# A change to a kernel

A Trainium2 kernel in raw Bass for eight cores. Each change is traced through the code before it is run; then its result is given, and at the end why.

## The inputs

The reference program's inputs, by name, type and shape, before any split over the cores:

~~~text
L0_attn_x: float32 [4, 4096, 2048]
L0_attn_Wq: float32 [2048, 2048]
L0_attn_bq: float32 [2048]
L0_attn_Wk: float32 [2048, 2048]
L0_attn_bk: float32 [2048]
L0_attn_Wv: float32 [2048, 2048]
L0_attn_bv: float32 [2048]
L0_attn_Wo: float32 [2048, 2048]
L0_attn_bo: float32 [2048]
L0_ffn_ln_w: float32 [2048]
L0_ffn_ln_b: float32 [2048]
L0_ffn_W1: float32 [8192, 2048]
L0_ffn_b1: float32 [8192]
L0_ffn_W2: float32 [2048, 8192]
L0_ffn_b2: float32 [2048]
~~~

## The kernel

This version passes the check below. Parts that the changes do not touch are left out, as marked.

~~~python
import math
import numpy as np
import concourse.bass as bass
import concourse.mybir as mybir
F32 = mybir.dt.float32
BF16 = mybir.dt.bfloat16
I32 = mybir.dt.int32
I16 = mybir.dt.int16
I8 = mybir.dt.int8
AF = mybir.ActivationFunctionType
ALU = mybir.AluOpType
AX = mybir.AxisListType
B, S, E, H, D = 4, 4096, 2048, 16, 128
F1 = 8192
T = 2048
KT = E // 128
INVSQ = 1.0 / math.sqrt(D)
EPS = 1e-5
QCLAMP = 2.0 ** -40
EXPMASK = 0x7F800000
INVBASE = 254 << 23
EXPMASK16 = 0x7F80
INVBASE16 = 254 << 7
MAGIC = 12582912.0
RSQ_SEED = 0x5F3759DF
SQ_SEED = 0x1FBD1DF5
GUARD = 1.06
UNITS = ([("V", 0, 0), ("V", 1, 0), ("K", 0, 0), ("Q", 0, 0), ("V", 2, 0), ("K", 1, 0), ("Q", 1, 0),
          ("K", 2, 0), ("Q", 2, 0), ("K", 3, 0), ("Q", 3, 0), ("V", 3, 0)]
         + [("V", 0, 1), ("K", 0, 1), ("K", 1, 1), ("V", 1, 1), ("K", 2, 1), ("K", 3, 1), ("V", 2, 1), ("V", 3, 1)])
PERIODS = [(0, 0), (0, 1), (1, 0), (1, 1), (0, 2), (1, 2), (0, 3), (1, 3)]
for _u in range(2, len(UNITS)):
    PERIODS += [(_u, b) for b in (range(4) if UNITS[_u][2] == 0 else range(4, 8))]
NP_ = len(PERIODS)
NE = 4 * NP_
USLOT = [0, 1, 2] + [k % 2 for k in range(len(UNITS) - 3)]
UUSE = [sum(1 for w in range(u) if USLOT[w] == USLOT[u]) for u in range(len(UNITS))]
ULAST = [max(p for p in range(NP_) if PERIODS[p][0] == u) for u in range(len(UNITS))]
NQ = 128
def period_of(kind, g, b):
    u = UNITS.index((kind, g, 0 if b < 4 else 1))
    return PERIODS.index((u, b))
def pe_order():
    first = [[p for p, (u, b) in enumerate(PERIODS) if u == w] for w in range(len(UNITS))]
    slots = [(first[1][b], s) for b in (0, 1) for s in (1, 3)]
    slots += [(first[u][2], s) for u in (0, 1) for s in (1, 3)]
    slots += [(first[u][b], 3) for u in (2, 3) for b in (1, 3)]
    slots += [(p, 3) for p in first[4]]
    slots += [(p, 3) for p in first[11]]
    slots += [(first[12][0], 3), (first[12][1], 2), (first[12][2], 0), (first[12][2], 3)]
    tiles = {x: 8 + k for k, x in enumerate(slots)}
    due = None
    yield ("T", 0)
    for p, (u, b) in enumerate(PERIODS):
        for s in range(4):
            if 4 * p + s + 1 < 8:
                yield ("T", 4 * p + s + 1)
            yield ("E", 4 * p + s)
            if s == 1 and due is not None:
                yield ("N", due)
                due = None
            if (p, s) in tiles:
                yield ("T", tiles[p, s])
        if UNITS[u][0] != "V":
            due = p
ORDER = list(pe_order())
QAFTER = {}
def _spread():
    slack, done = 0.0, 0
    first = 4 * ULAST[2] + 3
    for n, (what, i) in enumerate(ORDER):
        if what == "E":
            slack += 3.5 - (0.0 if UNITS[PERIODS[i // 4][0]][0] == "V" else 2.4)
            if i < first:
                slack = 0.0
        elif what == "T":
            slack -= 5.0
        elif what == "N":
            slack -= 0.7
        if slack >= 9.3:
            QAFTER[n] = 1
            done += 1
            slack -= 9.3
    return done
QA = _spread()
NC_, ND_ = 8, (8, 5, 5)
NB_ = NQ - QA - NC_ - sum(ND_)
QB = QA + NB_
assert QB % 2 == 0 and QB >= 64
CRING = [0, 1, 2, 3, 4, 5, 7]
RING = [1, 2, 3, 4, 5, 7, 0, 6]
VW = 130
XSLOT = [i % 4 if i < 16 else i % 2 for i in range(32)]
XUSE = [sum(1 for w in range(i) if XSLOT[w] == XSLOT[i]) for i in range(32)]
XPREV = [max([w for w in range(i) if XSLOT[w] == XSLOT[i]], default=None) for i in range(32)]
XLOADS = {j: [i for i in range(32) if XPREV[i] is not None and XPREV[i] - 1 == j] for j in range(-1, 32)}
LASTQ = max(u for u in range(12) if UNITS[u][0] != "V")
def b_chunk(gq):
    return (gq + 1) * NB_ // 64 > gq * NB_ // 64
F1_ORDER = [("F1", 0, 0), ("F1", 0, 1), ("F1", 1, 0), ("F2", 0), ("F1", 1, 1), ("F1", 2, 0), ("F2", 1),
            ("F1", 2, 1), ("F1", 3, 0), ("F2", 2), ("F1", 3, 1), ("F2", 3)]
HALVES = [x[1:] for x in F1_ORDER if x[0] == "F1"]
F2_PARTS = [[(16 * t + e, a) for e in range(16) for a in range(2)] for t in range(3)]
F2_PARTS.append([(48 + 8 * g + e, a) for g in range(2) for a in range(2) for e in range(8)])
F2_SEQ = [x for part in F2_PARTS for x in part]
GSLOT = {(0, 0): 0, (0, 1): 1, (1, 0): 2, (1, 1): 0, (2, 0): 1, (2, 1): 2, (3, 0): 0, (3, 1): 1}
def build():
    nc = bass.Bass("TRN2", target_bir_lowering=False)
    sems = {}
    def sem(name):
        if name not in sems:
            sems[name] = nc.alloc_semaphore(name)
        return sems[name]
    def din(name, shape, dtype=F32):
        return nc.dram_tensor(name, shape, dtype, kind="ExternalInput").ap()
    xs = din("xs", [S, E])
    xT = din("xT", [KT, 128, T])
    wv_u = din("wv_u", [4, 128, KT * 512])
    wk_u = din("wk_u", [4, 128, KT * 512])
    wq_u = din("wq_u", [4, 128, KT * 512])
# ... lines 121 to 123 left out
    bqT = din("bqT", [128, H])
    bkT = din("bkT", [128, H])
# ... lines 126 to 134 left out
    outT = nc.dram_tensor("outT", [KT, 128, T], F32, kind="ExternalOutput").ap()
    def dtmp(name, shape, dtype):
        return nc.dram_tensor(name, shape, dtype, kind="Internal").ap()
    k_t = dtmp("k_t", [H, 128, S], BF16)
    q_t = dtmp("q_t", [H, 128, T], BF16)
# ... lines 140 to 148 left out
    def const(name, shape, dtype):
        size = int(np.prod(shape[1:])) * (2 if dtype in (BF16, I16) else 4)
        t = nc.alloc_sbuf_tensor_at(name, shape, dtype, offset=top[0])
        top[0] += (size + 31) // 32 * 32
        return t
    ident = const("ident", [128, 128], BF16)
    ones = const("ones", [128, 128], BF16)
# ... lines 156 to 175 left out
    KB = 1024
    def at(name, shape, dtype, kb):
        return nc.alloc_sbuf_tensor_at(name, shape, dtype, offset=R0 + int(kb * KB))
# ... lines 179 to 183 left out
    xb = [at("xb_a", [128, E], F32, 152), at("xb_b", [128, E], F32, 160),
          at("xb_c", [128, E], F32, 144), at("xb_d", [128, E], F32, 188.125)]
    xnb = at("xnb", [128, 2, E], BF16, 168)
    stage = at("stage", [128, 2, 4, 4 * VW], BF16, 176)
    sq = at("sq", [128, 4, 512], BF16, 184.125)
    t1 = at("t1", [128, 2, 512], F32, 188.125)
    t2 = at("t2", [128, 2, 512], F32, 192.125)
    nall = at("nall", [128, 4, 48], F32, 184.125)
    cosb = at("cosb", [128, T], BF16, 196.125)
    ssb = at("ssb", [128, T], BF16, 200.125)
    av = at("av", [128, H, T], BF16, 0)
    wos = [at("wo_a", [128, KT, 512], BF16, 64), at("wo_b", [128, KT, 512], BF16, 188)]
    kts = [at("kt_a", [128, S], BF16, 152), at("kt_b", [128, S], BF16, 80)]
    qts = [at("qt_a", [128, T], BF16, 160), at("qt_b", [128, T], BF16, 88)]
# ... lines 198 to 219 left out
    psum = nc.alloc_psum_tensor("psum", [128, 8, 512], F32)
    def bk(i):
        return psum[:, i, :]
    def av_part(s):
        return psum[:, 4 + 2 * s:6 + 2 * s, 0:2 * VW].rearrange("p b (j c) -> p b j c", c=VW)
    def at_part(s):
        return psum[:, 4 + 2 * s:6 + 2 * s, 384:512].bitcast(BF16)
    def ln_slot(i):
        return i if i < 16 else 16 + i % 2
    def tp_half(n):
        return psum[:, 5 + n % 2, :].bitcast(BF16)
    def v_evict_count(e):
        a = sum(1 for x in range(e + 1) if UNITS[PERIODS[x // 4][0]][0] == "V")
        return a, e + 1 - a
    EV = [v_evict_count(e) for e in range(NE)]
    def is_v(e):
        return UNITS[PERIODS[e // 4][0]][0] == "V"
    def wait_evicted(eng, e):
        if is_v(e):
            eng.wait_ge(sem("s_vev"), EV[e][0])
        else:
            eng.wait_ge(sem("v_rope"), EV[e][1])
    def wait_stored(eng, p):
        eng.wait_ge(sem(f"st_done{p % 2}"), 16 * (p // 2 + 1))
    NORMS = [i for what, i in ORDER if what == "N"]
    NCOL = {}
# ... lines 246 to 251 left out
    def bcast_mid(a2d, n, m):
        return bass.AP(a2d.tensor, a2d.offset, [a2d.ap[0], [0, n], [1, m]])
    def bcast_in(a2d, n, m):
        return bass.AP(a2d.tensor, a2d.offset, [a2d.ap[0], [1, n], [0, m]])
    def chunk_src(c):
        src = w1h if c < 64 else w2h
        c = c % 64
        return src[c // 2, :, (c % 2) * 2048:(c % 2 + 1) * 2048]
    NQK = sum(1 for e in range(NE) if not is_v(e))
    with nc.Block() as blk:
        @blk.gpsimd
        def _(g):
            g.memset(ones[:], 1.0).then_inc(sem("g_ones"), 1)
            g.dma_start(ident[:], eye).then_inc(sem("c_id"), 16)
            def load_unit(u):
                kind, grp, _ = UNITS[u]
                src = {"V": wv_u, "K": wk_u, "Q": wq_u}[kind]
                s = USLOT[u]
                for k4 in range(4):
                    done = sem("w_first") if u == 0 and k4 < 2 else sem(f"w_ld{s}")
                    g.dma_start(wsl[s][:, 4 * k4:4 * k4 + 4, :],
                                src[grp, :, k4 * 2048:(k4 + 1) * 2048]).then_inc(done, 16)
            load_unit(0)
            for dst, src, name in ((bq_s, bqT, "c_bq"), (bk_s, bkT, "c_bk"), (bv_s, bvT, "c_bv"),
                                   (bo_s, boT, "c_bo"), (b1_s, b1T, "c_b1"), (b2_s, b2T, "c_b2")):
                g.dma_start(dst[:], src).then_inc(sem(name), 16)
            g.wait_ge(sem("s_xn"), 4)
            load_unit(1)
            g.wait_ge(sem("s_xn"), 10)
            load_unit(2)
            g.dma_start(cosb[:], cosT[:, 0:T]).then_inc(sem("c_cos"), 16)
            g.dma_start(ssb[:], ssT[:, 0:T]).then_inc(sem("c_ss"), 16)
            def rope_sum(e, nr):
                p = e // 4
                g.wait_ge(sem("v_rope"), nr + 1)
                if e % 4 == 0 and p >= 2:
                    wait_stored(g, p - 2)
                g.tensor_tensor(stage[:, p % 2, e % 4, 0:512], t1[:, nr % 2, :], t2[:, nr % 2, :],
                                ALU.add).then_inc(sem("v_st"), 1)
            after = {}
            for u in range(3, len(UNITS)):
                prev = max(w for w in range(u) if USLOT[w] == USLOT[u])
                after.setdefault(4 * ULAST[prev] + 3, []).append(u)
            nr = 0
            for e in range(NE):
                if not is_v(e):
                    rope_sum(e, nr)
                    nr += 1
                for u in after.get(e, ()):
                    g.wait_ge(sem("t_e"), e + 1)
                    load_unit(u)
                if e == 4 * ULAST[LASTQ] + 3:
                    g.dma_start(cosb[:], cosT[:, T:S]).then_inc(sem("c_cos"), 16)
                    g.dma_start(ssb[:], ssT[:, T:S]).then_inc(sem("c_ss"), 16)
                if e == 4 * ULAST[18] - 1:
                    g.wait_ge(sem("v_nm"), len(NORMS))
# ... lines 308 to 313 left out
            def load_wo(wu):
                for k4 in range(4):
                    g.dma_start(wos[wu % 2][:, 4 * k4:4 * k4 + 4, :],
                                wo_u[wu, :, k4 * 2048:(k4 + 1) * 2048]).then_inc(sem(f"wo_ld{wu % 2}"), 16)
# ... lines 318 to 321 left out
            def load_q(c):
                if c >= NQ:
                    return
                g.dma_start(qin[:, c % 2, :], chunk_src(c)).then_inc(sem(f"q_ldp{c % 2}"), 16)
            def after_q(c):
                g.wait_ge(sem("v_q"), c + 1)
                if c % 2 == 1:
                    et, gg = divmod(c // 2 - 32, 2)
                    g.dma_start(w2q[et, :, gg * 4096:(gg + 1) * 4096],
                                qout2[:].rearrange("p a b -> p (a b)")).then_inc(sem("q_st2"), 16)
                load_q(c + 2)
# ... lines 333 to 364 left out
        def _(sy):
            def load_x(i):
                if XPREV[i] is not None:
                    sy.wait_ge(sem("s_xn"), XPREV[i] + 1)
                sy.dma_start(xb[XSLOT[i]][:], xs[i * 128:(i + 1) * 128, :]).then_inc(sem(f"x_ld{XSLOT[i]}"), 16)
            def load_q(c):
                if c >= QB + 2:
                    return
                if c < 2:
                    sy.wait_ge(sem("t_e"), 4 * ULAST[2] + 4)
                sy.dma_start(qin[:, c % 2, :], chunk_src(c)).then_inc(sem(f"q_ld{c % 2}"), 16)
# ... lines 376 to 389 left out
            def load_head(h):
                s = h % 2
                if h >= 2:
                    sy.wait_ge(sem("t_s"), 64 * (h - 1))
                grp = h // 4
                need = ([period_of("K", grp, b) for b in range(8)] + [period_of("Q", grp, b) for b in range(4)]
                        + [period_of("V", grp, b) for b in range(8)])
                for par in range(2):
                    wait_stored(sy, max(p for p in need if p % 2 == par))
                sy.dma_start(kts[s][:], k_t[h]).then_inc(sem(f"k_ld{s}"), 16)
                sy.dma_start(qts[s][:], q_t[h]).then_inc(sem(f"qh_ld{s}"), 16)
                if h >= 2:
                    sy.wait_ge(sem("t_p"), 64 * (h - 1))
                sy.dma_start(vhs[s][:].rearrange("p a b -> p (a b)"), v_h[h]).then_inc(sem(f"v_ld{s}"), 16)
            def load_head0():
                sy.wait_ge(sem("s_tp"), 64)
                load_head(0)
            load_x(0)
            load_x(1)
            sy.wait_ge(sem("w_first"), 32)
            for i in [2, 3] + XLOADS[-1]:
                load_x(i)
            c = 0
            for n, (what, i) in enumerate(ORDER):
                if what == "T":
                    for w in XLOADS[i]:
                        load_x(w)
                if what == "E" and i == 4 * ULAST[2] + 3:
                    load_q(0)
                    load_q(1)
# ... lines 420 to 431 left out
            for par in range(2):
                sy.wait_ge(sem(f"st_done{par}"), 16 * (NP_ // 2))
            sy.wait_ge(sem("v_st"), NQK)
            sy.wait_ge(sem("s_sq"), NQK)
            sy.wait_ge(sem("v_cn"), 1)
            def load_p(m):
                if m >= 1:
                    sy.wait_ge(sem("v_hb"), m)
                sy.dma_start(hf32[:], xs[m * 128:(m + 1) * 128, :]).then_inc(sem("p_ld"), 16)
            load_p(0)
            sy.dma_start(lnw[:], lnw_t).then_inc(sem("c_lnw"), 16)
# ... lines 443 to 456 left out
            def load_xlt(tb, kt):
                if kt == 0 and tb >= 2:
                    sy.wait_ge(sem("t_f"), 64 * (tb - 1))
                sy.dma_start(xlt[tb % 2][:, kt, :],
                             xlq_h[tb * 512:(tb + 1) * 512, kt * 128:(kt + 1) * 128],
                             transpose=True).then_inc(sem(f"xl_ld{tb % 2}"), 16)
            def load_w1(f):
                t_, a = HALVES[f // 32]
                ot = a * 32 + f % 32
                if f >= 4:
                    sy.wait_ge(sem("t_f"), f - 3)
                sy.dma_start(w1t[:, f % 4].rearrange("p a b -> p (a b)"),
                             w1q[ot]).then_inc(sem(f"w1_ld{f % 4}"), 16)
            def load_w2(m):
                r, a = F2_SEQ[m]
                et = r % 16
                if m >= 4:
                    sy.wait_ge(sem("t_w2"), m - 3)
                sy.dma_start(w2t[:, m % 4].rearrange("p a b -> p (a b)"),
                             w2q[et, :, a * 4096:(a + 1) * 4096]).then_inc(sem(f"w2_ld{m % 4}"), 16)
# ... lines 477 to 503 left out
        @blk.tensor
        def _(t):
            t.wait_ge(sem("c_id"), 16)
            t.wait_ge(sem("g_ones"), 1)
            ntp = 0
            for what, i in ORDER:
                if what == "T":
                    t.wait_ge(sem("s_xn"), i + 1)
                    for hf in range(2):
                        if ntp >= 2:
                            t.wait_ge(sem("s_tp"), ntp - 1)
                        dst = tp_half(ntp)
                        for k in range(8):
                            col = (hf * 8 + k) * 128
                            mm = t.transpose(dst[:, k * 128:(k + 1) * 128], xnb[:, i % 2, col:col + 128], ident[:])
                        mm.then_inc(sem("t_tp"), 1)
                        ntp += 1
                elif what == "N":
                    k = NORMS.index(i)
                    t.wait_ge(sem("s_sq"), 4 * (k + 1))
                    if k >= 1:
                        t.wait_ge(sem("v_nm"), k)
                    for j in range(4):
                        mm = t.matmul(psum[32 * j:32 * j + 32, 7, :], ones[:, 0:32], sq[:, j, :], start=True, stop=True)
                    mm.then_inc(sem("t_n"), 1)
                else:
                    e = i
# ... lines 531 to 533 left out
                    if u == 0:
                        t.wait_ge(sem("w_first"), 32)
                    t.wait_ge(sem(f"w_ld{USLOT[u]}"), 64 * (UUSE[u] + 1) - (32 if USLOT[u] == 0 else 0))
                    t.wait_ge(sem("s_tp"), 2 * (4 * b + (s4 + 1 if kind == "V" else 4)))
                    if e >= 5:
                        wait_evicted(t, e - 5)
                    w = wsl[USLOT[u]]
                    for kt in range(KT):
# ... lines 542 to 544 left out
                        else:
                            mm = t.matmul(bk(e % 5), w[:, kt, s4 * 128:(s4 + 1) * 128], xnt[:, b % 6, kt, :],
                                          start=(kt == 0), stop=(kt == KT - 1))
                    mm.then_inc(sem("t_e"), 1)
            for e in range(NE - 5, NE):
                wait_evicted(t, e)
            def back(gq):
                t.wait_ge(sem("v_an"), gq + 1)
                for j in range(4):
                    mm = t.transpose(at_part(gq % 2)[:, j // 2, (j % 2) * 128:(j % 2 + 1) * 128],
                                     an[:, gq % 2, j, :], ident[:])
                mm.then_inc(sem("t_at"), 1)
            for gp in range(1024 + 2):
                if gp < 1024:
                    h, qb, i = gp // 64, (gp // 16) % 4, gp % 16
                    if gp % 64 == 0:
                        t.wait_ge(sem(f"k_ld{h % 2}"), 16 * (h // 2 + 1))
                        t.wait_ge(sem(f"qh_ld{h % 2}"), 16 * (h // 2 + 1))
                    if gp >= 2:
                        t.wait_ge(sem("s_p"), gp - 1)
                    for k in range(2):
                        kc = 2 * i + k
                        mm = t.matmul(bk(2 * (gp % 2) + k), kts[h % 2][:, kc * 128:(kc + 1) * 128],
                                      qts[h % 2][:, qb * 512:(qb + 1) * 512], start=True, stop=True)
                    mm.then_inc(sem("t_s"), 1)
                if gp >= 2:
                    gv = gp - 2
# ... lines 572 to 578 left out
                    for k in range(2):
                        kc = 2 * i + k
                        for j in range(4):
                            mm = t.matmul(out[:, j // 2, j % 2, 0:D + 1],
                                          pt[:, gv % 6, k * 512 + j * 128:k * 512 + (j + 1) * 128],
                                          vhs[h % 2][:, kc, 0:D + 1],
                                          start=(kc == 0 and j % 2 == 0), stop=(kc == 31 and j % 2 == 1))
                    mm.then_inc(sem("t_p"), 1)
                    if i == 11 and gq >= 1:
                        back(gq - 1)
            def bias_part(wu):
                if wu == 0:
                    t.wait_ge(sem("c_bv"), 16)
                    t.wait_ge(sem("v_av"), 64)
                for e4 in range(4):
                    for kt in range(KT):
                        mm = t.matmul(psum[:, 6, 4 * wu + e4:4 * wu + e4 + 1], wos[wu % 2][:, kt, e4 * 128:(e4 + 1) * 128],
                                      bv_s[:, kt:kt + 1], start=(kt == 0), stop=(kt == KT - 1))
                mm.then_inc(sem("t_bv"), 1)
            for wu in range(4):
                t.wait_ge(sem(f"wo_ld{wu % 2}"), 64 * (wu // 2 + 1))
# ... lines 600 to 624 left out
            def wait_bank(n):
                if n < 7:
                    t.wait_ge(sem("s_c"), max(k for k in range(64) if CRING[k % 7] == RING[n]) + 1)
                elif n < 8:
                    t.wait_ge(sem("v_boe"), 1)
                else:
                    kind, k = ev[n - 8]
                    t.wait_ge(sem("s_e1" if kind == "F1" else "s_e2"), k + 1)
            for step in F1_ORDER:
                if step[0] == "F1":
                    tb = step[1]
                    t.wait_ge(sem(f"xl_ld{tb % 2}"), 256 * (tb // 2 + 1))
                    for _ in range(32):
# ... lines 638 to 640 left out
                        for kt in range(KT):
                            mm = t.matmul(bk(RING[n % 8]), w1t[:, f % 4, kt, :], xlt[tb % 2][:, kt, :],
                                          start=(kt == 0), stop=(kt == KT - 1))
                        mm.then_inc(sem("t_f"), 1)
                        ev.append(("F1", f))
                        f += 1
                else:
                    tb = step[1]
                    first = len(ev)
                    for r, a in F2_PARTS[tb]:
# ... lines 651 to 656 left out
                        for k in range(32):
                            mm = t.matmul(bk(RING[n % 8]), w2t[:, m % 4, k, :], gsl[GSLOT[(tb, a)]][:, k, :],
                                          start=(a == 0 and k == 0), stop=(a == 1 and k == 31))
                        mm.then_inc(sem("t_w2"), 1)
                        m += 1
        @blk.scalar
        def _(sc):
            def normalize(i):
                sc.wait_ge(sem("v_ln"), i + 1)
                if i >= 2:
                    sc.wait_ge(sem("t_tp"), 2 * (i - 1))
                sc.activation(xnb[:, i % 2, :], xb[XSLOT[i]][:], AF.Identity,
                              bias=stt[:, ln_slot(i), 5:6], scale=stt[:, ln_slot(i), 4:5]).then_inc(sem("s_xn"), 1)
            def square(e, k):
                if k == 0:
                    sc.wait_ge(sem("c_bq"), 16)
                    sc.wait_ge(sem("c_bk"), 16)
                sc.wait_ge(sem("t_e"), e + 1)
                if k % 4 == 0 and k >= 4:
                    sc.wait_ge(sem("t_n"), k // 4)
                kind, grp, _ = UNITS[PERIODS[e // 4][0]]
                h = 4 * grp + e % 4
                sc.activation(sq[:, k % 4, :], bk(e % 5), AF.Square,
                              bias=(bk_s if kind == "K" else bq_s)[:, h:h + 1]).then_inc(sem("s_sq"), 1)
            def store_kq(p):
                kind, grp, _ = UNITS[PERIODS[p][0]]
                b = PERIODS[p][1]
                sc.wait_ge(sem("v_st"), EV[4 * p + 3][1])
                dst = (k_t if kind == "K" else q_t)[4 * grp:4 * grp + 4, :, b * 512:(b + 1) * 512]
                sc.dma_start(dst.rearrange("h d t -> d h t"),
                             stage[:, p % 2, :, 0:512]).then_inc(sem(f"st_done{p % 2}"), 16)
            normalize(0)
            ntp = nv = nk = non = 0
            held = None
            for what, i in ORDER:
                if what == "T":
# ... lines 693 to 700 left out
                                      tp_half(ntp).rearrange("p (a c) -> p a c", c=128),
                                      AF.Copy).then_inc(sem("s_tp"), 1)
                        ntp += 1
                    if i + 1 < 32:
                        normalize(i + 1)
                elif what == "E":
                    e = i
                    if is_v(e):
# ... lines 709 to 711 left out
                            wait_stored(sc, p - 2)
                        if e % 4 == 0 and (p < 2 or UNITS[PERIODS[p - 2][0]][0] != "V"):
                            if p == 0:
                                sc.wait_ge(sem("g_ones"), 1)
                            sc.activation(stage[:, p % 2].rearrange("p a (j c) -> p a j c", c=VW)[:, :, :, D:VW],
                                          ones[:, 0:32].rearrange("p (a j c) -> p a j c", a=4, j=4),
                                          AF.Copy).then_inc(sem("s_on"), 1)
# ... lines 719 to 724 left out
                        if e % 4 == 3:
# ... lines 726 to 728 left out
                            sc.dma_start(v_h[4 * grp:4 * grp + 4, :, b * 4 * VW:(b + 1) * 4 * VW].rearrange("h p x -> p h x"),
                                         stage[:, p % 2]).then_inc(sem(f"st_done{p % 2}"), 16)
                    else:
                        square(e, nk)
# ... lines 733 to 740 left out
            for gp in range(1024):
# ... lines 742 to 745 left out
                sc.activation(pt[:, gp % 6, :], psum[:, 2 * (gp % 2):2 * (gp % 2) + 2, :].rearrange("p a b -> p (a b)"),
                              AF.Exp, bias=cneg[:, h:h + 1], scale=INVSQ).then_inc(sem("s_p"), 1)
            for n in range(64):
                wu, tb, e4 = n // 16, (n // 4) % 4, n % 4
# ... lines 750 to 794 left out
        def _(v):
            own = [0]
            def mark(ins):
                ins.then_inc(sem("v_own"), 1)
                own[0] += 1
            def mine():
                v.wait_ge(sem("v_own"), own[0])
# ... lines 802 to 817 left out
            def stats(x, k, w):
                for j in range(4):
                    ins = v.bn_stats(bst[:, k, j, :], x[:, j * 512:(j + 1) * 512])
                mark(ins)
                mine()
                mark(v.bn_aggr(stt[:, w, 0:2], bst[:, k].rearrange("p a b -> p (a b)")))
                mine()
                rstd(stt[:, w], stt[:, w, 1:2])
            def layernorm(i):
                w = ln_slot(i)
                v.wait_ge(sem(f"x_ld{XSLOT[i]}"), 16 * (XUSE[i] + 1))
                if i >= 2:
                    v.wait_ge(sem("s_xn"), i - 1)
                stats(xb[XSLOT[i]], i % 2, w)
                v.scalar_tensor_tensor(stt[:, w, 5:6], stt[:, w, 0:1], -1.0, stt[:, w, 4:5],
                                       ALU.mult, ALU.mult).then_inc(sem("v_ln"), 1)
            def quant(c):
                k = c % 2
# ... lines 836 to 861 left out
                v.tensor_tensor(dst[:, :, k * 64:(k + 1) * 64], x8, bcast_mid(qsc[:], 32, 64),
                                ALU.mult).then_inc(sem("v_q"), 1)
            def rope_products(e, nr):
                p = e // 4
                kind, grp, _ = UNITS[PERIODS[p][0]]
                h = 4 * grp + e % 4
                b = PERIODS[p][1] % 4
                cols = slice(b * 512, (b + 1) * 512)
                bias = bk_s if kind == "K" else bq_s
                ps = bk(e % 5)
                v.wait_ge(sem("s_sq"), nr + 1)
                if nr % 2 == 0 and nr == 0:
                    for name in ("c_bq", "c_bk"):
                        v.wait_ge(sem(name), 16)
                half = 1 if PERIODS[p][1] >= 4 else 0
                v.wait_ge(sem("c_cos"), 16 * (half + 1))
                v.wait_ge(sem("c_ss"), 16 * (half + 1))
                k = nr % 2
                if nr >= 2:
                    v.wait_ge(sem("v_st"), nr - 1)
                v.scalar_tensor_tensor(t1[:, k, :], ps, bias[:, h:h + 1], cosb[:, cols], ALU.add, ALU.mult)
                v.scalar_tensor_tensor(t2[0:64, k, :], psum[64:128, e % 5, :], bias[64:128, h:h + 1],
                                       ssb[64:128, cols], ALU.add, ALU.mult)
                v.scalar_tensor_tensor(t2[64:128, k, :], psum[0:64, e % 5, :], bias[0:64, h:h + 1],
                                       ssb[0:64, cols], ALU.add, ALU.mult).then_inc(sem("v_rope"), 1)
            def guard():
                v.wait_ge(sem("nm_ld"), 16)
                for a in range(4):
                    mark(v.tensor_reduce(kqm[:, 0].rearrange("p (g a) -> p a g", a=4)[:, a, :],
                                         nall[:, a, 0:32].rearrange("p (g b) -> p g b", b=8), AX.X, ALU.max))
                    mark(v.tensor_reduce(kqm[:, 1].rearrange("p (g a) -> p a g", a=4)[:, a, :],
                                         nall[:, a, 32:48].rearrange("p (g b) -> p g b", b=4), AX.X, ALU.max))
                mine()
                mark(v.tensor_tensor(kqm[:, 0], kqm[:, 0], kqm[:, 1], ALU.mult))
                mine()
                mark(v.tensor_single_scalar(kqm[:, 1].bitcast(I32), kqm[:, 0].bitcast(I32), 1, ALU.logical_shift_right))
                mine()
                mark(v.tensor_scalar(kqm[:, 0].bitcast(I32), kqm[:, 1].bitcast(I32), 1, SQ_SEED, ALU.mult, ALU.add))
                mine()
                v.tensor_scalar(cneg[:], kqm[:, 0], -INVSQ * GUARD, None, ALU.mult).then_inc(sem("v_cn"), 1)
            layernorm(0)
            layernorm(1)
            nr = c = 0
            for n, (what, i) in enumerate(ORDER):
                if what == "T":
                    if i + 2 < 32:
                        layernorm(i + 2)
                elif what == "E" and not is_v(i):
                    rope_products(i, nr)
# ... lines 911 to 919 left out
                if what == "E" and i == 4 * ULAST[18] + 3:
                    guard()
            def prep(m, part):
                w = 16 + m % 2
                hb3 = hb[:].rearrange("p (j b) -> p j b", b=64)
                if part == 0:
                    v.wait_ge(sem("p_ld"), 16 * (m + 1))
                    mine()
                    mark(v.tensor_scalar(xp[:], hf32[:], stt[:, m, 4:5], stt[:, m, 5:6], ALU.mult, ALU.add))
                    mine()
                    stats(xp, m % 2, w)
                    mark(v.scalar_tensor_tensor(stt[:, w, 5:6], stt[:, w, 0:1], -1.0, stt[:, w, 4:5],
                                                ALU.mult, ALU.mult))
                elif part == 1:
                    if m == 0:
                        v.wait_ge(sem("c_lnw"), 16)
                        v.wait_ge(sem("c_lnb"), 16)
                    mine()
                    mark(v.tensor_scalar(hf32[:], xp[:], stt[:, w, 4:5], stt[:, w, 5:6], ALU.mult, ALU.add))
                    mine()
                    mark(v.tensor_tensor(hf32[:], hf32[:], lnw[:], ALU.mult))
                elif part == 2:
                    mine()
                    v.tensor_tensor(hb[:], hf32[:], lnb[:], ALU.add).then_inc(sem("v_hb"), 1)
                    v.wait_ge(sem("v_hb"), m + 1)
                    mark(v.tensor_reduce(pam[:, 0:64], hb[:].rearrange("p (j b) -> p b j", b=64), AX.X, ALU.max,
                                         apply_absolute_value=True))
                else:
                    mine()
                    mark(v.tensor_single_scalar(psc[:, 0:64].bitcast(I16), pam[:, 0:64].bitcast(I16), EXPMASK16,
                                                ALU.bitwise_and))
                    mine()
                    mark(v.tensor_scalar(psc[:, 0:64], psc[:, 0:64], QCLAMP, 2.0 ** -6, ALU.max, ALU.mult))
                    mine()
                    mark(v.tensor_scalar(piv[:, 0:64].bitcast(I16), psc[:, 0:64].bitcast(I16), -1, INVBASE16,
                                         ALU.mult, ALU.add))
                    mine()
                    mark(v.tensor_tensor(hb3, hb3, bcast_mid(piv[:, 0:64], 32, 64), ALU.mult))
                    mine()
                    mark(v.tensor_scalar(hb[:], hb[:], MAGIC, MAGIC, ALU.add, ALU.subtract))
                    mine()
                    mark(v.tensor_scalar(hb[:], hb[:], 127.0, None, ALU.min))
                    mine()
                    if m >= 1:
                        v.wait_ge(sem("xlq_st"), 16 * m)
                    v.tensor_tensor(xq[:].rearrange("p (j b) -> p j b", b=64), hb3,
                                    bcast_mid(psc[:, 0:64], 32, 64), ALU.mult).then_inc(sem("v_prep"), 1)
            def normalize(gq):
                s = gq % 2
                v.wait_ge(sem("t_p"), 16 * (gq + 1))
                got = av_part(s)
                r4 = rec[:, s, :].rearrange("p (b j) -> p b j", b=2)
                mark(v.reciprocal(r4, got[:, :, :, D]))
                mine()
                if gq >= 2:
                    v.wait_ge(sem("t_at"), gq - 1)
                rb = bass.AP(r4.tensor, r4.offset, [r4.ap[0], [2, 2], [1, 2], [0, D]])
                v.tensor_tensor(an[:, s].rearrange("p (b j) d -> p b j d", b=2), got[:, :, :, 0:D], rb,
                                ALU.mult).then_inc(sem("v_an"), 1)
            def keep(gq):
                h, qb = gq // 4, gq % 4
                v.wait_ge(sem("t_at"), gq + 1)
                v.tensor_copy(av[:, h, qb * 512:(qb + 1) * 512].rearrange("p (b q) -> p b q", b=2),
                              at_part(gq % 2)).then_inc(sem("v_av"), 1)
            for gq in range(64):
                if b_chunk(gq):
                    quant(c)
                    c += 1
                if gq >= 1:
                    keep(gq - 1)
                if gq == 0:
                    normalize(0)
                    prep(0, 0)
                else:
                    prep(gq // 4, gq % 4)
                    normalize(gq)
            keep(63)
            assert c == QB
            for wu in range(4):
                if wu == 3:
                    v.wait_ge(sem("c_bo"), 16)
                    v.wait_ge(sem("t_bv"), 4)
                    v.tensor_tensor(boe[:], psum[:, 6, 0:16], bo_s[:], ALU.add).then_inc(sem("v_boe"), 1)
                for _ in range(NC_ // 4):
                    quant(c)
                    c += 1
            def gquant(hidx, quarter):
# ... lines 1007 to 1027 left out
                mine()
                v.tensor_tensor(x, x, bcast_mid(psc[:], 32, 128), ALU.mult).then_inc(sem("v_gq"), 1)
            def epilogue(r):
                if r == 0:
# ... lines 1032 to 1041 left out
                mine()
                v.tensor_tensor(ob[:, r % 3, :], fo[:], ob[:, r % 3, :], ALU.add).then_inc(sem("v_out"), 1)
            waiting = []
            hidx = r = 0
# ... lines 1046 to 1065 left out
PERM = np.arange(E).reshape(64, 2, 16).transpose(2, 1, 0).reshape(-1)
_ROPE_BASE = 10000.0
def _rope_tables():
    inv_freq = 1.0 / _ROPE_BASE ** (np.arange(0, D, 2, dtype=np.float32) / D)
    pos = np.arange(S, dtype=np.float32)
    freqs = np.outer(pos, inv_freq)
    emb = np.concatenate([freqs, freqs], axis=-1)
    cos = np.cos(emb).astype(np.float32)
    sin = np.sin(emb).astype(np.float32)
    ss = np.concatenate([sin[:, :64], -sin[:, 64:]], axis=1)
    return cos, ss
def _units(w):
    return np.ascontiguousarray(w.T.reshape(KT, 128, 4, 512).transpose(2, 1, 0, 3).reshape(4, 128, KT * 512))
def _cols(b):
    return np.ascontiguousarray(b.reshape(-1, 128).T)
def _stage(inputs, core, shared, cos, ss):
    b, h = core // 2, core % 2
    x = inputs["L0_attn_x"]
    perm = np.concatenate([np.arange(h * T, (h + 1) * T), np.arange((1 - h) * T, (2 - h) * T)])
    d = dict(shared)
    d["xs"] = np.ascontiguousarray(x[b][perm][:, PERM])
    d["xT"] = np.ascontiguousarray(x[b, h * T:(h + 1) * T][:, PERM].T.reshape(KT, 128, T))
    d["cosT"] = np.ascontiguousarray(cos[perm].T)
    d["ssT"] = np.ascontiguousarray(ss[perm].T)
    return d
def kernel(**inputs):
    from concourse.bass_utils import run_bass_kernel_spmd
    inputs = {k: np.ascontiguousarray(np.asarray(v, dtype=np.float32))
              for k, v in inputs.items()}
    w1 = inputs["L0_ffn_W1"].reshape(2, 2, 64, 16, 2, 64, 32).transpose(0, 3, 4, 5, 1, 6, 2)
    w2 = inputs["L0_ffn_W2"][PERM].reshape(16, 2, 64, 2, 128, 32).transpose(0, 3, 4, 1, 5, 2)
    b1 = inputs["L0_ffn_b1"].reshape(2, 128, 32).transpose(1, 0, 2)
    shared = {
        "wq_u": _units(inputs["L0_attn_Wq"][:, PERM]),
        "wk_u": _units(inputs["L0_attn_Wk"][:, PERM]),
        "wv_u": _units(inputs["L0_attn_Wv"][:, PERM]),
        "wo_u": _units(inputs["L0_attn_Wo"][PERM]),
        "w1h": np.ascontiguousarray(w1).reshape(32, 128, 4096),
        "w2h": np.ascontiguousarray(w2).reshape(32, 128, 4096),
        "bqT": _cols(inputs["L0_attn_bq"]),
        "bkT": _cols(inputs["L0_attn_bk"]),
        "bvT": _cols(inputs["L0_attn_bv"]),
        "boT": _cols(inputs["L0_attn_bo"][PERM]),
        "b1T": np.ascontiguousarray(b1).reshape(128, 64),
# ... lines 1110 to 1114 left out
    cos, ss = _rope_tables()
# ... lines 1116 to 1124 left out
~~~

## The check

Each version is built for the chip and then run in the instruction-level simulator with its race detector on. The run must end, and the outputs must be finite and agree with the reference within bounds. A version can fail by a data race, a semaphore race, a deadlock, NaN or inf, wrong values, a read of memory that it has not written, or a refusal by the build. The simulator fills memory that was never written with NaN and refuses most reads of bytes that still belong to an earlier tile.

## Change 1, to the kernel above

~~~diff
--- before.py
+++ after.py
@@ -65,25 +65,26 @@
             due = p
 ORDER = list(pe_order())
 QAFTER = {}
+SPACE = 11.0
 def _spread():
     slack, done = 0.0, 0
     first = 4 * ULAST[2] + 3
     for n, (what, i) in enumerate(ORDER):
         if what == "E":
-            slack += 3.5 - (0.0 if UNITS[PERIODS[i // 4][0]][0] == "V" else 2.4)
+            slack += 3.5 - (0.0 if UNITS[PERIODS[i // 4][0]][0] == "V" else 1.65)
             if i < first:
                 slack = 0.0
         elif what == "T":
             slack -= 5.0
         elif what == "N":
             slack -= 0.7
-        if slack >= 9.3:
+        if slack >= SPACE:
             QAFTER[n] = 1
             done += 1
-            slack -= 9.3
+            slack -= SPACE
     return done
 QA = _spread()
-NC_, ND_ = 8, (8, 5, 5)
+NC_, ND_ = 8, (9, 4, 1)
 NB_ = NQ - QA - NC_ - sum(ND_)
 QB = QA + NB_
 assert QB % 2 == 0 and QB >= 64
@@ -97,6 +98,12 @@
 LASTQ = max(u for u in range(12) if UNITS[u][0] != "V")
 def b_chunk(gq):
     return (gq + 1) * NB_ // 64 > gq * NB_ // 64
+def preps(gq):
+    if gq < 2:
+        return []
+    if gq < 4:
+        return [(0, 2 * gq - 4), (0, 2 * gq - 3)]
+    return [(gq // 4, gq % 4)]
 F1_ORDER = [("F1", 0, 0), ("F1", 0, 1), ("F1", 1, 0), ("F2", 0), ("F1", 1, 1), ("F1", 2, 0), ("F2", 1),
             ("F1", 2, 1), ("F1", 3, 0), ("F2", 2), ("F1", 3, 1), ("F2", 3)]
 HALVES = [x[1:] for x in F1_ORDER if x[0] == "F1"]
@@ -186,8 +193,7 @@
     xnb = at("xnb", [128, 2, E], BF16, 168)
     stage = at("stage", [128, 2, 4, 4 * VW], BF16, 176)
     sq = at("sq", [128, 4, 512], BF16, 184.125)
-    t1 = at("t1", [128, 2, 512], F32, 188.125)
-    t2 = at("t2", [128, 2, 512], F32, 192.125)
+    tt = at("tt", [128, 4, 512], F32, 188.125)
     nall = at("nall", [128, 4, 48], F32, 184.125)
     cosb = at("cosb", [128, T], BF16, 196.125)
     ssb = at("ssb", [128, T], BF16, 200.125)
@@ -239,6 +245,9 @@
             eng.wait_ge(sem("s_vev"), EV[e][0])
         else:
             eng.wait_ge(sem("v_rope"), EV[e][1])
+    def pair_products(n):
+        a, b = (1, 2) if n % 2 == 0 else (2, 1)
+        return tt[:, 0, :], tt[:, a, :], tt[:, b, :], tt[:, 3, :]
     def wait_stored(eng, p):
         eng.wait_ge(sem(f"st_done{p % 2}"), 16 * (p // 2 + 1))
     NORMS = [i for what, i in ORDER if what == "N"]
@@ -261,7 +270,15 @@
     with nc.Block() as blk:
         @blk.gpsimd
         def _(g):
-            g.memset(ones[:], 1.0).then_inc(sem("g_ones"), 1)
+            g.memset(ones[:, 0:64], 1.0).then_inc(sem("g_ones"), 1)
+            g.wait_ge(sem("g_ones"), 1)
+            g.memset(ones[0:64, 64:96], 1.0).then_inc(sem("g_ones"), 1)
+            g.wait_ge(sem("g_ones"), 2)
+            g.memset(ones[0:64, 96:128], 0.0).then_inc(sem("g_ones"), 1)
+            g.wait_ge(sem("g_ones"), 3)
+            g.memset(ones[64:128, 64:96], 0.0).then_inc(sem("g_ones"), 1)
+            g.wait_ge(sem("g_ones"), 4)
+            g.memset(ones[64:128, 96:128], 1.0).then_inc(sem("g_ones"), 1)
             g.dma_start(ident[:], eye).then_inc(sem("c_id"), 16)
             def load_unit(u):
                 kind, grp, _ = UNITS[u]
@@ -277,17 +294,18 @@
                 g.dma_start(dst[:], src).then_inc(sem(name), 16)
             g.wait_ge(sem("s_xn"), 4)
             load_unit(1)
-            g.wait_ge(sem("s_xn"), 10)
+            g.wait_ge(sem("s_xn"), 13)
             load_unit(2)
             g.dma_start(cosb[:], cosT[:, 0:T]).then_inc(sem("c_cos"), 16)
             g.dma_start(ssb[:], ssT[:, 0:T]).then_inc(sem("c_ss"), 16)
-            def rope_sum(e, nr):
+            def rope_sums(e, nr):
                 p = e // 4
                 g.wait_ge(sem("v_rope"), nr + 1)
-                if e % 4 == 0 and p >= 2:
+                if e % 4 == 1 and p >= 2:
                     wait_stored(g, p - 2)
-                g.tensor_tensor(stage[:, p % 2, e % 4, 0:512], t1[:, nr % 2, :], t2[:, nr % 2, :],
-                                ALU.add).then_inc(sem("v_st"), 1)
+                x1c, x1s, x2s, x2c = pair_products(nr // 2)
+                g.tensor_tensor(stage[:, p % 2, e % 4 - 1, 0:512], x1c, x2s, ALU.subtract).then_inc(sem("v_st"), 1)
+                g.tensor_tensor(stage[:, p % 2, e % 4, 0:512], x2c, x1s, ALU.add).then_inc(sem("v_st"), 1)
             after = {}
             for u in range(3, len(UNITS)):
                 prev = max(w for w in range(u) if USLOT[w] == USLOT[u])
@@ -295,7 +313,8 @@
             nr = 0
             for e in range(NE):
                 if not is_v(e):
-                    rope_sum(e, nr)
+                    if e % 2 == 1:
+                        rope_sums(e, nr)
                     nr += 1
                 for u in after.get(e, ()):
                     g.wait_ge(sem("t_e"), e + 1)
@@ -396,8 +415,10 @@
                         + [period_of("V", grp, b) for b in range(8)])
                 for par in range(2):
                     wait_stored(sy, max(p for p in need if p % 2 == par))
-                sy.dma_start(kts[s][:], k_t[h]).then_inc(sem(f"k_ld{s}"), 16)
-                sy.dma_start(qts[s][:], q_t[h]).then_inc(sem(f"qh_ld{s}"), 16)
+                rows = slice(64 * (h % 2), 64 * (h % 2) + 64)
+                for half in range(2):
+                    sy.dma_start(kts[s][64 * half:64 * half + 64], k_t[h // 2 * 2 + half, rows]).then_inc(sem(f"k_ld{s}"), 16)
+                    sy.dma_start(qts[s][64 * half:64 * half + 64], q_t[h // 2 * 2 + half, rows]).then_inc(sem(f"qh_ld{s}"), 16)
                 if h >= 2:
                     sy.wait_ge(sem("t_p"), 64 * (h - 1))
                 sy.dma_start(vhs[s][:].rearrange("p a b -> p (a b)"), v_h[h]).then_inc(sem(f"v_ld{s}"), 16)
@@ -406,14 +427,16 @@
                 load_head(0)
             load_x(0)
             load_x(1)
+            load_x(2)
             sy.wait_ge(sem("w_first"), 32)
-            for i in [2, 3] + XLOADS[-1]:
+            for i in [3] + [w for w in XLOADS[-1] if w < 16]:
                 load_x(i)
             c = 0
             for n, (what, i) in enumerate(ORDER):
                 if what == "T":
                     for w in XLOADS[i]:
-                        load_x(w)
+                        if w < 16:
+                            load_x(w)
                 if what == "E" and i == 4 * ULAST[2] + 3:
                     load_q(0)
                     load_q(1)
@@ -504,7 +527,7 @@
         @blk.tensor
         def _(t):
             t.wait_ge(sem("c_id"), 16)
-            t.wait_ge(sem("g_ones"), 1)
+            t.wait_ge(sem("g_ones"), 5)
             ntp = 0
             for what, i in ORDER:
                 if what == "T":
@@ -524,7 +547,8 @@
                     if k >= 1:
                         t.wait_ge(sem("v_nm"), k)
                     for j in range(4):
-                        mm = t.matmul(psum[32 * j:32 * j + 32, 7, :], ones[:, 0:32], sq[:, j, :], start=True, stop=True)
+                        mm = t.matmul(psum[64 * (j // 2):64 * (j // 2) + 64, 7, :], ones[:, 64:128], sq[:, j, :],
+                                      start=(j % 2 == 0), stop=(j % 2 == 1))
                     mm.then_inc(sem("t_n"), 1)
                 else:
                     e = i
@@ -558,8 +582,8 @@
                 if gp < 1024:
                     h, qb, i = gp // 64, (gp // 16) % 4, gp % 16
                     if gp % 64 == 0:
-                        t.wait_ge(sem(f"k_ld{h % 2}"), 16 * (h // 2 + 1))
-                        t.wait_ge(sem(f"qh_ld{h % 2}"), 16 * (h // 2 + 1))
+                        t.wait_ge(sem(f"k_ld{h % 2}"), 32 * (h // 2 + 1))
+                        t.wait_ge(sem(f"qh_ld{h % 2}"), 32 * (h // 2 + 1))
                     if gp >= 2:
                         t.wait_ge(sem("s_p"), gp - 1)
                     for k in range(2):
@@ -667,6 +691,10 @@
                     sc.wait_ge(sem("t_tp"), 2 * (i - 1))
                 sc.activation(xnb[:, i % 2, :], xb[XSLOT[i]][:], AF.Identity,
                               bias=stt[:, ln_slot(i), 5:6], scale=stt[:, ln_slot(i), 4:5]).then_inc(sem("s_xn"), 1)
+                for w in range(16, 32):
+                    if XPREV[w] == i:
+                        sc.wait_ge(sem("s_xn"), i + 1)
+                        sc.dma_start(xb[XSLOT[w]][:], xs[w * 128:(w + 1) * 128, :]).then_inc(sem(f"x_ld{XSLOT[w]}"), 16)
             def square(e, k):
                 if k == 0:
                     sc.wait_ge(sem("c_bq"), 16)
@@ -686,6 +714,7 @@
                 sc.dma_start(dst.rearrange("h d t -> d h t"),
                              stage[:, p % 2, :, 0:512]).then_inc(sem(f"st_done{p % 2}"), 16)
             normalize(0)
+            normalize(1)
             ntp = nv = nk = non = 0
             held = None
             for what, i in ORDER:
@@ -701,7 +730,9 @@
                                       tp_half(ntp).rearrange("p (a c) -> p a c", c=128),
                                       AF.Copy).then_inc(sem("s_tp"), 1)
                         ntp += 1
-                    if i + 1 < 32:
+                    if i < 6:
+                        normalize(i + 2)
+                    elif 7 <= i < 31:
                         normalize(i + 1)
                 elif what == "E":
                     e = i
@@ -712,7 +743,7 @@
                             wait_stored(sc, p - 2)
                         if e % 4 == 0 and (p < 2 or UNITS[PERIODS[p - 2][0]][0] != "V"):
                             if p == 0:
-                                sc.wait_ge(sem("g_ones"), 1)
+                                sc.wait_ge(sem("g_ones"), 5)
                             sc.activation(stage[:, p % 2].rearrange("p a (j c) -> p a j c", c=VW)[:, :, :, D:VW],
                                           ones[:, 0:32].rearrange("p (a j c) -> p a j c", a=4, j=4),
                                           AF.Copy).then_inc(sem("s_on"), 1)
@@ -826,7 +857,7 @@
             def layernorm(i):
                 w = ln_slot(i)
                 v.wait_ge(sem(f"x_ld{XSLOT[i]}"), 16 * (XUSE[i] + 1))
-                if i >= 2:
+                if i >= 18:
                     v.wait_ge(sem("s_xn"), i - 1)
                 stats(xb[XSLOT[i]], i % 2, w)
                 v.scalar_tensor_tensor(stt[:, w, 5:6], stt[:, w, 0:1], -1.0, stt[:, w, 4:5],
@@ -876,14 +907,13 @@
                 half = 1 if PERIODS[p][1] >= 4 else 0
                 v.wait_ge(sem("c_cos"), 16 * (half + 1))
                 v.wait_ge(sem("c_ss"), 16 * (half + 1))
-                k = nr % 2
                 if nr >= 2:
                     v.wait_ge(sem("v_st"), nr - 1)
-                v.scalar_tensor_tensor(t1[:, k, :], ps, bias[:, h:h + 1], cosb[:, cols], ALU.add, ALU.mult)
-                v.scalar_tensor_tensor(t2[0:64, k, :], psum[64:128, e % 5, :], bias[64:128, h:h + 1],
-                                       ssb[64:128, cols], ALU.add, ALU.mult)
-                v.scalar_tensor_tensor(t2[64:128, k, :], psum[0:64, e % 5, :], bias[0:64, h:h + 1],
-                                       ssb[0:64, cols], ALU.add, ALU.mult).then_inc(sem("v_rope"), 1)
+                x1c, x1s, x2s, x2c = pair_products(nr // 2)
+                by_cos, by_sin = (x1c, x1s) if e % 2 == 0 else (x2c, x2s)
+                v.scalar_tensor_tensor(by_sin, ps, bias[:, h:h + 1], ssb[:, cols], ALU.add, ALU.mult)
+                v.scalar_tensor_tensor(by_cos, ps, bias[:, h:h + 1], cosb[:, cols],
+                                       ALU.add, ALU.mult).then_inc(sem("v_rope"), 1)
             def guard():
                 v.wait_ge(sem("nm_ld"), 16)
                 for a in range(4):
@@ -901,10 +931,13 @@
                 v.tensor_scalar(cneg[:], kqm[:, 0], -INVSQ * GUARD, None, ALU.mult).then_inc(sem("v_cn"), 1)
             layernorm(0)
             layernorm(1)
+            layernorm(2)
             nr = c = 0
             for n, (what, i) in enumerate(ORDER):
                 if what == "T":
-                    if i + 2 < 32:
+                    if i < 5:
+                        layernorm(i + 3)
+                    elif 6 <= i < 30:
                         layernorm(i + 2)
                 elif what == "E" and not is_v(i):
                     rope_products(i, nr)
@@ -987,12 +1020,9 @@
                     c += 1
                 if gq >= 1:
                     keep(gq - 1)
-                if gq == 0:
-                    normalize(0)
-                    prep(0, 0)
-                else:
-                    prep(gq // 4, gq % 4)
-                    normalize(gq)
+                for x in preps(gq):
+                    prep(*x)
+                normalize(gq)
             keep(63)
             assert c == QB
             for wu in range(4):
@@ -1072,8 +1102,8 @@
     emb = np.concatenate([freqs, freqs], axis=-1)
     cos = np.cos(emb).astype(np.float32)
     sin = np.sin(emb).astype(np.float32)
-    ss = np.concatenate([sin[:, :64], -sin[:, 64:]], axis=1)
-    return cos, ss
+    return cos, sin
+PAIRS = np.arange(E).reshape(8, 2, 2, 64).transpose(0, 2, 1, 3).reshape(-1)
 def _units(w):
     return np.ascontiguousarray(w.T.reshape(KT, 128, 4, 512).transpose(2, 1, 0, 3).reshape(4, 128, KT * 512))
 def _cols(b):
@@ -1096,14 +1126,14 @@
     w2 = inputs["L0_ffn_W2"][PERM].reshape(16, 2, 64, 2, 128, 32).transpose(0, 3, 4, 1, 5, 2)
     b1 = inputs["L0_ffn_b1"].reshape(2, 128, 32).transpose(1, 0, 2)
     shared = {
-        "wq_u": _units(inputs["L0_attn_Wq"][:, PERM]),
-        "wk_u": _units(inputs["L0_attn_Wk"][:, PERM]),
+        "wq_u": _units(inputs["L0_attn_Wq"][PAIRS][:, PERM]),
+        "wk_u": _units(inputs["L0_attn_Wk"][PAIRS][:, PERM]),
         "wv_u": _units(inputs["L0_attn_Wv"][:, PERM]),
         "wo_u": _units(inputs["L0_attn_Wo"][PERM]),
         "w1h": np.ascontiguousarray(w1).reshape(32, 128, 4096),
         "w2h": np.ascontiguousarray(w2).reshape(32, 128, 4096),
-        "bqT": _cols(inputs["L0_attn_bq"]),
-        "bkT": _cols(inputs["L0_attn_bk"]),
+        "bqT": _cols(inputs["L0_attn_bq"][PAIRS]),
+        "bkT": _cols(inputs["L0_attn_bk"][PAIRS]),
         "bvT": _cols(inputs["L0_attn_bv"]),
         "boT": _cols(inputs["L0_attn_bo"][PERM]),
         "b1T": np.ascontiguousarray(b1).reshape(128, 64),
~~~

### Trace

1. Hunks in order.
- `SPACE = 11.0`, 1.65, `ND_ = (9, 4, 1)`: the quant-chunk split between phases (QA, NB_, QB).
- `preps`: the order of `prep` parts over gq.
- `tt` [128,4,512] F32 at 188.125 replaces t1 and t2; `pair_products` picks its slots.
- `ones` is filled by five memsets, `g_ones` reaching 5; `load_unit(2)` waits `s_xn` 13.
- `rope_sums` runs per pair, two increments of `v_st`.
- `load_head` splits each K and Q load in two; the waits become 32 per load.
- x loads with w >= 16 move to the scalar queue; x2 is loaded earlier.
- The norm matmul writes 64 rows in two accumulating steps in bank 7.
- `normalize` and `layernorm` run further ahead; a `s_xn` wait goes for i < 18.
- `rope_products` makes two full-width products; the host permutes Wq, Wk, bq, bk by PAIRS and drops the sine's sign.

2. Chunk counts. QB = 128 - 8 - 14 = 106 whatever QA is: even and at least 64, so the assert holds. There are 80 periods, and the budget starts at e = 47. It gives 24 V periods × 14 = 336, 44 others × 7.4 ≈ 326, minus 15 tiles × 5 and about 45 norms × 0.7: about 555, so QA ≈ 50 and NB_ ≈ 56. `b_chunk` yields at most one chunk per gq while NB_ ≤ 64, and `assert c == QB` holds because the floors sum to NB_. The tail is 8 + 9 + 4 + 1 chunks, 106 to 127. The old split (8, 5, 5) also cut between an even and an odd chunk, so the odd size 9 is not a new shape. The consumers of `ND_` and `QAFTER` are left out.

3. preps. gq 2 gives (0,0),(0,1); gq 3 gives (0,2),(0,3); gq 4 gives (1,0). All 64 parts occur once in order. Do adjacent parts race? Part 1 opens with `mine()`, which covers part 0's last marked write; part 3 likewise covers the reduce. `v_hb` reaches 1 at gq 3, and `prep(1, 0)` at gq 4 waits `p_ld` 32, whose load needs `v_hb` 1. The order is kept. The sync lines that interleave these loads with others are partly left out.

4. The `tt` slots. Pair n uses 0, a, b, 3 with a and b swapping each pair. Pair 0: x1c=0, x1s=1, x2s=2, x2c=3. The subtract reads 0 and 2 (`v_st` 1), the add reads 3 and 1 (`v_st` 2). nr=2 waits `v_st` 1 and writes 0 and 2 (x1s of pair 1): exactly the subtract's inputs. nr=3 waits `v_st` 2 and writes 3 and 1: the add's inputs. nr=4 waits `v_st` 3; pair 1's subtract reads 0 and slot 1, and pair 2 writes 0 and 1. This is closed by `v.wait_ge(sem("v_st"), nr - 1)`. Could the add's increment arrive before the subtract's? Each Q7 core runs them in order and an instruction completes when all eight cores do, by the Trainium skill's GPSIMD page, so no.

5. Does the pair wait deadlock? nr=1 has no wait; Pool needs `v_rope` 2; nr=2 needs `v_st` 1, which follows. Non-V periods have four entries, so nr and e share parity. `store_kq` needs `v_st` of 4p+3, which needs `v_rope` of 4p+3. The first stage write is at e%4 == 1, and `wait_stored(g, p - 2)` precedes both halves.

6. Products and bank release. Both products read `bk(e % 5)` after `s_sq`, so Square and VectorE do not overlap. `v_rope` sits on the second product of a strict FIFO queue. Bank reuse waits on it through `wait_evicted`.

7. Does `tt` meet xb_d (188.125 to 196.125)? Its last tile is x15. T15 falls in period 5, before E32 on TensorE, and waits `s_xn` 16; the first product at e=32 waits through `s_sq` on `t_e`. Closed. cosb starts at 196.125 and stays outside.

8. Rotation values. PAIRS orders each pair of heads as (half, head, 64). An even tile holds both heads' first halves, an odd tile the second halves. The cosine and sine rows repeat every 64, so row p fits frequency p%64. x1·cos − x2·sin and x2·cos + x1·sin equal the old form with its sign inside `ss`. Bias columns carry the same permutation. `load_head` takes rows 64·(h%2) of k_t[2·(h//2)+half] into partitions 64·half, restoring the head for K and for Q alike.

9. Load counts. Two DMAs of 16 give 32 per head on `k_ld` and on `qh_ld`; the waits say 32·(h//2+1). Head h's loads follow `t_s` 64·(h−1), so increments of different heads do not mix.

10. Norms. lhsT is ones[:, 64:128]: columns 64–95 are 1 on partitions 0–63, columns 96–127 are 1 on partitions 64–127. Output rows 0–31 sum the first head, 32–63 the second. j=0 starts and j=1 adds in quadrants 0–1; j=2 starts quadrants 2–3, leaving the first group's bits alone since the PSUM page clears per written quadrant. Quadrant a is head a, as `guard` reads it. The zeros are written before use: `t.wait_ge(sem("g_ones"), 5)`, with each memset waiting on the previous one.

11. Run-ahead lists. VectorE: 0, 1, 2, then T0–T4 give 3–7, T6–T29 give 8–31. ScalarE: 0, 1, then T0–T5 give 2–7, T7–T30 give 8–31. Complete. `normalize(i+2)` waits `t_tp` 2(i+1), both halves of tile i, before reusing its xnb slot. The removed wait protected stt rows: rows 0–15 are unique, 16 and 17 are first used by tiles 16 and 17, and tile 18 onward keeps it. `rstd` scratch is left out but belongs to VectorE.

12. x loads on the scalar queue. x16 follows `normalize(12)` and `s_xn` 13; that implies `v_ln` 13, so the statistics have read xb_a and `x_ld0` stood at 64 before x16 adds to it. x18 follows `normalize(16)` at T15; `layernorm(18)` comes at T16. No increment from the two queues overlaps on one semaphore. Sync loads x5 to x15 at T0 to T10, with x4 before. `layernorm(7)` at T4 needs x7, hence `s_xn` 4, made at ScalarE's T1: no cycle.

13. Pool's wait for `s_xn` 13 needs `normalize(12)` at T11, in period 3. Periods 0 to 7 use only units 0 and 1, both loaded earlier. No cycle.

14. No fault appears. The riskiest new access is the rotating x1s/x2s slot in `tt`, closed by the `v_st` wait of nr − 1. What stays open is the left-out chunk scheduling, which takes new counts. The forecast is a pass.

Verdict before the run: it passes the check (chance of passing: 83 in 100).

### Result

The version passed the check. It also gave the right result on a Trainium2 chip.

## Why change 1 passed

A near version failed with a data race:

~~~text
RaceCondition: Serialization hazard (Pool instruction with Q7 core 4 writing SBUF partitions 64-79 then Pool instruction with Q7 core 0 writing SBUF partitions 64-79): the earlier instruction is Pool instruction #5 and engine Pool is only synchronized with Pool instructions through #4 when the current instruction issues; two Q7 cores both reading, or both writing, the same 16 SBUF partitions at the same time can corrupt data and hang the Pool engine (seen on trn2 hardware). Make the Pool engine wait for the earlier instruction's completion before it issues the current one.
Earlier instruction:
[cut]
~~~

From that version to this one:

~~~diff
--- before.py
+++ after.py
@@ -272,7 +272,11 @@
         def _(g):
             g.memset(ones[:, 0:64], 1.0).then_inc(sem("g_ones"), 1)
+            g.wait_ge(sem("g_ones"), 1)
             g.memset(ones[0:64, 64:96], 1.0).then_inc(sem("g_ones"), 1)
+            g.wait_ge(sem("g_ones"), 2)
             g.memset(ones[0:64, 96:128], 0.0).then_inc(sem("g_ones"), 1)
+            g.wait_ge(sem("g_ones"), 3)
             g.memset(ones[64:128, 64:96], 0.0).then_inc(sem("g_ones"), 1)
+            g.wait_ge(sem("g_ones"), 4)
             g.memset(ones[64:128, 96:128], 1.0).then_inc(sem("g_ones"), 1)
             g.dma_start(ident[:], eye).then_inc(sem("c_id"), 16)
~~~

The place most easily broken is the new filling of `ones`. The kernel's single memset became five, and they start at two different partitions. The rule comes from the message: two Q7 cores both reading, or both writing, the same 16 partitions need a Pool wait on the earlier instruction's completion. It speaks of partitions only; where two of these memsets share partitions, their columns are disjoint. The skill page on GPSIMD likewise says that consecutive Pool instructions are no barrier between cores.

Cores are counted from an operand's start partition. In `g.memset(ones[:, 0:64], 1.0)` core 4 writes partitions 64-79. In `g.memset(ones[64:128, 64:96], 0.0)` core 0 writes those same partitions. The message names core 4, then core 0, on 64-79. As printed it does not name the memsets. But only the waits between them differ, only the first spans all 128 partitions, and the fourth is the first to start at 64, so the pair is the first memset with the fourth.

The only lines that differ are the four `g.wait_ge(sem("g_ones"), ...)`. Pool now waits for count 1 before the second memset, so the first is complete long before the fourth. The second and third both start at 0, and the fourth and fifth both at 64, so the same cores serve each pair. Which wait alone would suffice is not run. The rotating `tt` slots hold separately, through `v.wait_ge(sem("v_st"), nr - 1)`.

The trace in hindsight. Step 10 came nearest the decisive place: it records "each memset waiting on the previous one". It uses that for zeros written before TensorE reads them, and never asks which Q7 cores share partitions 64-79, so the danger shown by the near version went untested. Step 4's account of the `tt` slots recounts correctly: nr=2 writes 0 and 2 after `v_st` 1, nr=3 writes 3 and 1 after `v_st` 2. Steps 2, 3, 11 and 14 rest partly on left-out lines: users of `ND_` and `QAFTER`, the sync interleaving, `rstd`. The result settles, for this run, the doubt in step 14 over the new chunk counts.

To carry over. When one Pool instruction is split into several with different start partitions, count the Q7 cores from each start and check that Pool waits on completion wherever different cores meet the same 16 partitions, even in disjoint columns.
